# Gated delta-rule linear attention block with MLP and expert mixture

A Trainium2 kernel in raw Bass, and a series of changes to it. Each change is traced through the code, then its result is given.

The kernel runs one stream per engine, over two blocks of 128 tokens and four heads, ordered by named semaphores with explicit counts. PE forms Gram products in PSUM, DVE scales them by `E1` and `E2` into `AT1`, `AT2`, `PT1` and `PT2`, and a five-level doubling over `LEVELS` builds `X` and `XT`, with PE writing `UB` and `XB` and DVE and Act copying them out. The results feed the `f_bank`, `r_bank` and `o_bank` products, which Act and DVE evacuate into `F`, `R2`, `osq` and `og`. Between these steps PE issues `moe_product(e)` into `wp_bank[e]`, Act copies it out in `evac_wp(e)`, and Pool splits it into `wphi` and `wplo` in `split_wp(e)`. The eight banks `B[0]` to `B[7]` are reused under many names, so each new PE writer depends on a count posted by the last reader.

## The inputs

The reference program's inputs, by name, type and shape:

~~~text
x: float32 [1, 256, 256]
ctx_2048: float32 [1, 4096, 512]
mask_BxS2_if0: int32 [1, 4096]
L0_xattn_W_in: float32 [256, 256]
L0_xattn_b_in: float32 [256]
L0_xattn_g_res: float32 [256]
L0_xattn_g_init: float32 [512]
L0_attn_ln1_g: float32 [256]
L0_attn_ln1_b: float32 [256]
L0_attn_ln2_g: float32 [256]
L0_attn_ln2_b: float32 [256]
L0_attn_rms_in_w: float32 [256]
L0_attn_Wq: float32 [256, 256]
L0_attn_Wk: float32 [256, 256]
L0_attn_Wv: float32 [256, 512]
L0_attn_conv_q_w: float32 [256, 4]
L0_attn_conv_k_w: float32 [256, 4]
L0_attn_conv_v_w: float32 [512, 4]
L0_attn_Wa: float32 [256, 4]
L0_attn_dt_bias: float32 [4]
L0_attn_A_log: float32 [4]
L0_attn_Wb: float32 [256, 4]
L0_attn_Wg: float32 [256, 512]
L0_attn_o_norm_w: float32 [128]
L0_attn_Wo: float32 [512, 256]
L0_attn_W2: float32 [256, 256]
L0_attn_b2: float32 [256]
L0_ffn_Wr: float32 [256, 8]
L0_ffn_Wi: float32 [8, 256, 256]
L0_ffn_Wo: float32 [8, 256, 256]
~~~

## The kernel

This version passes the check below. Parts that the changes do not touch are left out, as marked.

~~~python
import concourse.bass as bass
from concourse import mybir
from contextlib import ExitStack
import numpy as np
T, D, P = 256, 256, 128
H, KD, VD, TAPS = 4, 64, 128, 4
E, LENS, CTXD = 8, 4096, 512
NBLK = T // P
LCOL = LENS // P
LN_EPS, RMS_EPS, QK_EPS = 1e-5, 1e-5, 1e-6
QC, KC, VC, GC, ABC, WCOLS = 0, 256, 512, 1024, 1536, 1544
LEVELS = (2, 4, 8, 16, 32)
ATANH = (1 / 15, 1 / 13, 1 / 11, 1 / 9, 1 / 7, 1 / 5, 1 / 3)
CONST = {}
_at = 0
for _name, _width in (("reset", 3 * LCOL), ("tri_lt", P), ("ident", P), ("iota16", 16), ("scol", 2),
                      ("mask_d", 16), ("mask_lt", 16), ("earlier", E * E), ("headones", 2),
                      ("decay", 3 * P), ("tri_le", P), ("tri_gt", P),
                      ("levels", 64 * (1 + len(LEVELS))), ("ident64", 64)):
    CONST[_name] = (_at, _at + _width)
    _at += _width
NFIRST = CONST["decay"][0]
NCONST = _at
G_RES, RMS_W, O_W, CONV, NCOLS = 0, 2, 4, 5, 5 + 8 * TAPS
R_GINIT, R_BIN, R_LN1G, R_LN1B, R_LN2G, R_LN2B, R_DTB, R_ALOG, NROWS = 0, 256, 512, 768, 1024, 1280, 1536, 1540, 1544
def shape_constants():
    c = np.zeros((P, NCONST), np.float32)
    def put(name, a):
        c[:a.shape[0], CONST[name][0]:CONST[name][1]] = a
# ... lines 30 to 37 left out
    L = np.where(lag >= 0, b * a ** np.maximum(lag, 0), 0.0)
# ... lines 39 to 41 left out
    for m in (1,) + LEVELS:
        up = (j[:, None] // m + 1 == j[None] // m) & (j[:, None] // m % 2 == 0)
        masks.append(np.tile(-up.astype(np.float32), (2, 1)))
    put("levels", np.concatenate(masks, 1))
    put("ident64", np.tile(np.eye(64), (2, 1)))
    put("headones", i[:, None] // KD == np.arange(2)[None])
    put("scol", i[:, None] + 1 + P * np.arange(2)[None])
    put("iota16", np.tile(np.arange(16), (P, 1)))
    put("earlier", np.tile((np.arange(E)[None] < np.arange(E)[:, None]).reshape(-1), (P, 1)))
    put("mask_d", np.eye(16))
    put("mask_lt", np.arange(16)[:, None] < np.arange(16)[None])
    put("reset", np.tile((np.arange(3 * LCOL) % LCOL != 0), (P, 1)))
    return c
def program(nc, A_x, A_ctx, A_lens, A_consts, A_cols, A_rows, A_b2, A_win, A_wcat, A_wo, A_w2, A_wr, A_wit, A_fwo, out):
    f32, f32r, bf16, i32 = mybir.dt.float32, mybir.dt.float32r, mybir.dt.bfloat16, mybir.dt.int32
    ALU, ACT, AX = mybir.AluOpType, mybir.ActivationFunctionType, mybir.AxisListType
    ctx = ExitStack()
    with ctx:
        def sb(name, shape, dt=f32):
            return ctx.enter_context(nc.sbuf_tensor(name, shape, dt))
        def sem(name):
            return ctx.enter_context(nc.semaphore(name))
        def sb_twice(name, later, shape, later_dt):
            with nc.sbuf_tensor(name, shape, f32) as first:
                pass
            return first, sb(later, shape, later_dt)
# ... lines 68 to 84 left out
        def C(name, parts=P):
            return consts[0:parts, CONST[name][0]:CONST[name][1]]
        ident = C("ident")
        def level_mask(i, r=slice(0, P)):
            at = CONST["levels"][0] + 64 * i
            return consts[r, at:at + 64].unsqueeze(1).broadcast_to([r.stop - r.start, H, 64])
# ... lines 91 to 166 left out
        X = sb("X", [P, NBLK, H, 64])
        XT = sb("XT", [P, NBLK, H, 64])
        U = sb("U", [P, NBLK, H, 64])
        U128 = sb("U128", [64, NBLK, H, 64])
        XTF = sb("XTF", [P, NBLK, H, P])
        vp = sb("vp", [P, NBLK, H, VD])
        F = sb("F", [P, NBLK, H, VD])
# ... lines 174 to 215 left out
        B = [ctx.enter_context(nc.psum_tensor(f"B{i}", [P, 512], f32)) for i in range(8)]
        names = """ld_x ld_ctx ld_lens ld_consts ld_cols ld_rows ld_b2 ld_win ld_wcat ld_wo ld_w2 ld_wr st_out
# ... lines 218 to 226 left out
            f_ready0 f_ready1 g_masked0 g_masked1 g_ready gate_mm k0_done k1_done kss_done ld_first pool_set
            q0_done q1_done qss_done silu_k silu_q silu_v v01_done v23_done v_copied tap_last0 tap_last1 tap_last2
            tap_last3 conv_k""".split()
        S = {n: sem(n) for n in names}
# ... lines 231 to 237 left out
        EARLY = 3
        wp_bank = (B[6], B[7], B[6], B[5], B[4], B[6], B[4], B[5])
        UB, XB = (B[1], B[6]), (B[7], B[0])
# ... lines 241 to 243 left out
        v_bank = (B[4], B[5])
        f_bank = ((B[7], B[0]), (B[1], B[6]))
        r_bank = (B[1], B[6])
        o_bank = ((B[2], B[3]), (B[4], B[5]))
        turn_bank = (B[7], B[0])
        sum_bank = (B[1], B[6])
# ... lines 250 to 270 left out
        def _(pool):
            n = [0]
            def link(ins):
                ins.then_inc(S["pool_step"], 1)
                n[0] += 1
                pool.wait_ge(S["pool_step"], n[0])
# ... lines 277 to 285 left out
            def split(hi, lo, of):
                link(pool.tensor_scalar(hi, of, 1.0, 0.0, ALU.mult, ALU.add))
                return pool.tensor_tensor(lo, of, hi.bitcast(f32), ALU.subtract)
            def split_wp(e):
                pool.wait_ge(S["wp_ready"], e + 1)
                split(wphi[:, e], wplo[:, e], wp[:, :, e]).then_inc(S["wp_split"], 1)
            pool.wait_ge(S["ld_x"], 16)
# ... lines 293 to 304 left out
            def convolve(tile, i):
                for lag in range(TAPS):
                    c = CONV + TAPS * tile + TAPS - 1 - lag
                    o = cv[:, tile] if lag == 0 else vtap[:, lag - 1, lag:T]
                    mul = pool.tensor_scalar(o, vraw[:, i, 0:T - lag], cols[:, c:c + 1], 0.0, ALU.mult, ALU.add)
                    link(mul)
                    if lag == 0:
                        continue
                    add = pool.tensor_tensor(cv[:, tile, lag:T], cv[:, tile, lag:T], o, ALU.add)
                    if lag < TAPS - 1:
                        link(add)
                add.then_inc(S["conv_pool"], 1)
# ... lines 317 to 320 left out
            pool.tensor_tensor(XT[:, 0], U[:, 0], C("ident64").unsqueeze(1).broadcast_to([P, H, 64]), ALU.add)\
                .then_inc(S["xt_base0"], 1)
            pool.wait_ge(S["v_copied"], 1)
            convolve(6, 0)
            pool.wait_ge(S["conv_pool"], 1)
# ... lines 326 to 328 left out
            for b in range(NBLK):
                pool.wait_ge(S["at_ready"], 4 * (b + 1))
                e = E1[:, :, 0:P] if b == 0 else E2[:]
                pool.tensor_tensor(e, e, C("tri_le").unsqueeze(1).broadcast_to([P, H, P]), ALU.mult)\
                    .then_inc(S["masked_e"], 1)
            pool.wait_ge(S["v_copied"], 2)
            pool.wait_ge(S["conv_pool"], 2)
            convolve(4, 0)
# ... lines 337 to 349 left out
        def _(act):
# ... lines 351 to 356 left out
            act.dma_start(b2row[:], A_b2).then_inc(S["ld_b2"], 16)
            def evac_wp(e):
                act.wait_ge(S["wp_done"], e + 1)
                act.activation(wp[:, :, e], wp_bank[e][:].rearrange("p (m d) -> p m d", m=2), ACT.Copy)\
                    .then_inc(S["wp_ready"], 1)
            act.wait_ge(S["var_a"], 1)
            act.activation(sd[:], mv[:, :, 1], ACT.Sqrt, scale=1.0 + RMS_EPS, bias=eps[:, 1:2]).then_inc(S["sd_a"], 1)
# ... lines 364 to 369 left out
            act.wait_ge(S["ld_cols"], 16)
            act.activation(xT[:, 1], B[1][:, 0:T], ACT.Copy, scale=cols[:, G_RES + 1:G_RES + 2]).then_inc(S["xT1"], 1)
            act.wait_ge(S["var_1"], 1)
            act.activation(sd1[:, 0], mv1[:, :, 1], ACT.Sqrt, bias=eps[:, 0:1]).then_inc(S["sd_b"], 1)
            act.activation(sd1[:, 1], mv1[:, :, 1], ACT.Sqrt, scale=1.0 + LN_EPS, bias=eps[:, 1:2]).then_inc(S["sd_b"], 1)
            evac_wp(0)
            for b in range(NBLK):
                act.wait_ge(S["z_ready"], b + 1)
# ... lines 378 to 381 left out
            for b in range(NBLK):
                act.wait_ge(S["z0_ready"], b + 1)
                act.activation(x1[:, b], B[3 + b][:, 0:D], ACT.Copy).then_inc(S["x1_copied"], 1)
            act.wait_ge(S["hh_turned"], 2)
            act.activation(hT[:, 1], B[1][:, 0:T], ACT.Copy, scale=cols[:, RMS_W + 1:RMS_W + 2]).then_inc(S["hT1"], 1)
            evac_wp(1)
            evac_wp(2)
            act.wait_ge(S["ld_rows"], 16)
            act.activation(expA[:], rows[:, R_ALOG:R_ALOG + H], ACT.Exp).then_inc(S["expA_ready"], 1)
            def last_tap(tile, done):
                act.wait_ge(S[done], 1)
                at = tile_at.get(tile, 0)
                act.activation(cv[:, tile], tile_bank[tile][:, at:at + T], ACT.Copy,
                               scale=cols[:, CONV + TAPS * tile + 3:CONV + TAPS * tile + 4]).then_inc(S[f"tap_last{tile}"], 1)
            def silu(tile, conv, done):
                act.wait_ge(S[conv[0]], conv[1])
                act.activation(sv[:, tile], cv[:, tile], ACT.Silu).then_inc(S[done], 1)
            act.wait_ge(S["ea_ready"], 1)
            act.activation(ex[:], ea[:], ACT.Exp).then_inc(S["exp_a"], 1)
            last_tap(2, "k0_done")
            last_tap(3, "k1_done")
            def silu_gate(b):
                act.wait_ge(S["gate_mm"], b + 1)
                act.activation(sg[:, b].rearrange("p h v -> p (h v)"), gate_bank[b][:], ACT.Silu)\
                    .then_inc(S["gate_done"], 1)
            def copy_v(i, done):
                act.wait_ge(S[done], 1)
                if i == 1:
                    act.wait_ge(S["conv_pool"], 2)
                act.activation(vraw[:].rearrange("p i t -> p (i t)"), B[4][:], ACT.Copy)\
                    .then_inc(S["v_copied"], 1)
            silu_gate(0)
            silu(2, ("conv_k", 1), "silu_k")
            silu(3, ("conv_k", 2), "silu_k")
            silu_gate(1)
            def decay(i, o):
                act.wait_ge(S["decay_mm"], i + 1)
                act.activation(o, decay_bank[i][:].rearrange("p (h t) -> p h t", h=H), ACT.Exp)\
                    .then_inc(S["decay_exp"], 1)
# ... lines 421 to 423 left out
            for b in range(NBLK):
                act.wait_ge(S["a_turned"], b + 1)
                act.activation(Ats[:, b].rearrange("p h t -> p (h t)"), XB[b][:], ACT.Copy).then_inc(S["ats_ready"], 1)
                if b == 0:
                    decay(2, E1[:, :, P:T])
            last_tap(0, "q0_done")
            for level in range(len(LEVELS)):
                for b in range(NBLK):
                    act.wait_ge(S["x_done"], 2 * level + b + 1)
                    if level == len(LEVELS) - 1:
                        act.wait_ge(S["xt64_done"], b + 1)
                    act.activation(X[:, b].rearrange("p h t -> p (h t)"), XB[b][:, 0:256], ACT.Copy)\
                        .then_inc(S["x_ready"], 1)
                if level == 0:
                    last_tap(1, "q1_done")
                if level == 1:
                    act.activation(warm[:], eps[:, 0:1], ACT.Silu)
                    copy_v(1, "v01_done")
                if level == 2:
                    silu(0, ("conv_q", 1), "silu_q")
                    silu(1, ("conv_q", 2), "silu_q")
                    evac_wp(3)
                if level == 3:
                    evac_wp(4)
                    silu(4, ("conv_pool", 3), "silu_v")
                    silu(5, ("conv_pool", 4), "silu_v")
                    silu(6, ("conv_pool", 1), "silu_v")
                    silu(7, ("conv_pool", 2), "silu_v")
            act.wait_ge(S["pool_set"], 2)
            for b in range(NBLK):
                act.wait_ge(S["xt64_ready"], b + 1)
                for i in range(2):
                    r = slice(64 * i, 64 * i + 64)
                    ins = act.activation(XTF[r, b, :, r], XT[r, b], ACT.Copy)
                ins.then_inc(S["xtf_diag"], 1)
            def square_o(b):
                for p_ in range(2):
                    act.wait_ge(S["o_done"], 2 * b + p_ + 1)
                    act.activation(osq[:, b, 2 * p_:2 * p_ + 2].rearrange("p h v -> p (h v)"),
                                   o_bank[b][p_][:, 0:256], ACT.Square).then_inc(S["osq_ready"], 1)
            for b in range(NBLK):
                act.wait_ge(S["f_done"], 2 * b + 1)
                act.activation(F[:, b, 0:2].rearrange("p h v -> p (h v)"), f_bank[b][0][:, 0:256], ACT.Copy)\
                    .then_inc(S["f_ready0"], 1)
                if b == 0:
                    act.activation(warm[:], eps[:, 0:1], ACT.Sqrt)
                    square_o(0)
            for b in range(NBLK):
                if b == 1:
                    square_o(1)
                act.wait_ge(S["oms_ready"], b + 1)
                act.activation(osd[:, b], omv[:, b], ACT.Sqrt).then_inc(S["sd_o"], 1)
            evac_wp(5)
            for b in range(NBLK):
                act.wait_ge(S["og_turned"], b + 1)
                act.activation(ogT[:, b].rearrange("p h t -> p (h t)"), turn_bank[b][:], ACT.Copy,
                               scale=cols[:, O_W:O_W + 1]).then_inc(S["ogt_ready"], 1)
            for b in range(NBLK):
# ... lines 482 to 484 left out
            act.wait_ge(S["h2_turned"], 2)
            act.activation(h2T[:, 1], turn_bank[1][:, 0:T], ACT.Copy).then_inc(S["h2t1"], 1)
            for b in range(NBLK):
                act.wait_ge(S["w2_done"], b + 1)
                act.activation(ge[:, b], sum_bank[b][:, 0:D], ACT.Gelu).then_inc(S["gelu_ready"], 1)
            act.activation(warm[:], eps[:, 0:1], ACT.Exp)
            evac_wp(6)
            evac_wp(7)
            act.wait_ge(S["x3_turned"], 2)
            act.activation(x3hi[:, 1], turn_bank[1][:, 0:T], ACT.Copy).then_inc(S["x3t1"], 1)
            act.wait_ge(S["lsh_ready"], 1)
            act.activation(pe_[:], lsh[:], ACT.Exp).then_inc(S["pe_ready"], 1)
        @block.tensor
        def _(pe):
            mm = pe.matmul
            def turn(src, banks, ready, done):
                for k in range(2):
                    for b in range(NBLK):
                        if k == 0:
                            pe.wait_ge(S[ready], b + 1)
                        ins = pe.transpose(banks[k][:, b * P:(b + 1) * P], src[:, b, k * P:(k + 1) * P], ident)
                    ins.then_inc(S[done], 1)
            def moe_product(e, halves=(0, 1)):
                pe.wait_ge(ld_moe[e // 2], 32)
                if e == 2:
                    pe.wait_ge(S["wp_ready"], 1)
                for m in halves:
                    for k in range(2):
                        ins = mm(wp_bank[e][:, m * D:(m + 1) * D], wit[:, e, k, m * P:(m + 1) * P], fwo[:, e, k],
                                 start=(k == 0), stop=(k == 1))
                if m == 1:
                    ins.then_inc(S["wp_done"], 1)
# ... lines 517 to 543 left out
            for b in range(NBLK):
                for k in range(2):
                    ins = mm(B[3 + b][:, 0:D], gT[:, k, b * P:(b + 1) * P], dep[:, k], start=False, stop=(k == 1))
                ins.then_inc(S["x1_done"], 1)
            moe_product(0)
            moe_product(1)
            moe_product(2, (0,))
            turn(hh, (B[0], B[1]), "hh_ready", "hh_turned")
            moe_product(2, (1,))
            pe.wait_ge(S["hT0"], 1)
            pe.wait_ge(S["hT1"], 1)
# ... lines 555 to 560 left out
            def project(tile):
                at, c = tile_at.get(tile, 0), tile_col[tile]
                for k in range(2):
                    ins = mm(tile_bank[tile][:, at:at + T], wcat[:, k, c:c + P], hT[:, k], start=(k == 0), stop=(k == 1))
                return ins
# ... lines 566 to 568 left out
            for b in range(NBLK):
                if b == 1:
                    pe.wait_ge(S["wp_ready"], 2)
                for k in range(2):
                    ins = mm(gate_bank[b][:], hT[:, k, b * P:(b + 1) * P], wcat[:, k, GC:GC + H * VD],
                             start=(k == 0), stop=(k == 1))
                ins.then_inc(S["gate_mm"], 1)
            def squares(sq, col, done):
                for b in range(NBLK):
                    for i in range(2):
                        at = col + H * b + 2 * i
                        ins = mm(small[:, at:at + 2], sq[:, i, b * P:(b + 1) * P], C("headones"), start=True, stop=True)
                ins.then_inc(S[done], 1)
            def gram(a0, done, parities=(0, 1)):
                for odd in parities:
                    r = slice(64 * odd, 64 * odd + 64)
                    for blk in range(NBLK):
                        for i in range(2):
                            at, t = (2 * blk + i) * P, slice(blk * P, (blk + 1) * P)
                            ins = mm(gram_bank[odd][:, at:at + P], sv[r, 2 + i, t], sv[r, a0 + i, t],
                                     start=True, stop=True)
                    ins.then_inc(S[done], 1)
            def cross_gram(a0, done):
                for odd in range(2):
                    r = slice(64 * odd, 64 * odd + 64)
                    for i in range(2):
                        ins = mm(cross_bank[odd][:, i * P:(i + 1) * P], sv[r, 2 + i, 0:P], sv[r, a0 + i, P:T],
                                 start=True, stop=True)
                    ins.then_inc(S[done], 1)
            pe.wait_ge(S["silu_k"], 2)
            gram(2, "kk_done")
            pe.wait_ge(S["g_masked0"], 1)
            mm(decay_bank[0][:], C("tri_gt"), gM[:, 0].rearrange("p h t -> p (h t)"), start=True, stop=True)\
# ... lines 602 to 610 left out
            def turn_a(b):
                pe.wait_ge(S["at_ready"], 4 * (b + 1))
                if b == 0:
                    pe.wait_ge(S["gate_done"], 2)
                for h in range(H):
                    src = AT1[:, h, 0:P] if b == 0 else AT2[:, h]
                    ins = pe.transpose(XB[b][:, h * P:(h + 1) * P], src, ident)
                ins.then_inc(S["a_turned"], 1)
            turn_a(0)
            pe.wait_ge(S["wp_ready"], 3)
            mm(decay_bank[2][:], C("tri_gt"), g[:, 0].unsqueeze(2).broadcast_to([P, H, P]), start=True, stop=False)
            mm(decay_bank[2][:], ones[:], gM[:, 1].rearrange("p h t -> p (h t)"), start=False, stop=True)\
                .then_inc(S["decay_mm"], 1)
            turn_a(1)
            pe.wait_ge(S["kse_ready"], 1)
            pe.wait_ge(S["v_copied"], 1)
            cross_gram(2, "kk_done")
            def tiles64(b, fn):
                for h in range(H):
                    for i in range(2):
                        ins = fn(h, slice(64 * i, 64 * i + 64))
                return ins
            def double_u(level, b):
                if level == 0:
                    pe.wait_ge(S["ats_ready"], b + 1)
                    pe.wait_ge(S[f"xt_base{b}"], 1)
                else:
                    pe.wait_ge(S["xt_ready"], 2 * (level - 1) + b + 1)
                tiles64(b, lambda h, r: mm(UB[b][r, 64 * h:64 * h + 64], Ats[r, b, h, r], XT[r, b, h],
                                           start=True, stop=True)).then_inc(S["u_done"], 1)
            def double_x(level, b):
                pe.wait_ge(S["u_ready"], 2 * level + b + 1)
                tiles64(b, lambda h, r: mm(XB[b][r, 64 * h:64 * h + 64], U[r, b, h], X[r, b, h],
                                           start=False, stop=True, skip_group_check=True))\
                    .then_inc(S["x_done"], 1)
            def turn_v(b):
                pe.wait_ge(S["wp_ready"], 5)
                pe.wait_ge(S["silu_v"], 4)
                if b == 1:
                    pe.wait_ge(S["qe_ready"], 1)
                for h in range(H):
                    ins = pe.transpose(v_bank[b][:, h * P:(h + 1) * P], sv[:, 4 + h, b * P:(b + 1) * P], ident)
                ins.then_inc(S["v_turned"], 1)
            for level in range(len(LEVELS)):
                for b in range(NBLK):
                    double_u(level, b)
                    if level == 0:
                        pe.wait_ge(S[f"x_base{b}"], 1)
                        mm(XB[b][:, 0:256], ident, X[:, b].rearrange("p h t -> p (h t)"), start=True, stop=True,
                           skip_group_check=True)
                if level == 0:
                    project(0).then_inc(S["q0_done"], 1)
                if level == 1:
                    pe.wait_ge(S["at_ready"], 12)
                    project(4)
                if level == 2:
                    moe_product(3, (0,))
                if level == 3:
                    pe.wait_ge(S["v_copied"], 2)
                    moe_product(4, (0,))
                if level == 4:
                    turn_v(0)
                for b in range(NBLK):
                    double_x(level, b)
                    if level == len(LEVELS) - 1:
                        tiles64(b, lambda h, r: mm(UB[b][r, 256 + 64 * h:256 + 64 * h + 64], X[r, b, h], U[r, b, h],
                                                   start=True, stop=True)).then_inc(S["xt64_done"], 1)
                if level == 0:
                    project(1).then_inc(S["q1_done"], 1)
                if level == 1:
                    project(5).then_inc(S["v01_done"], 1)
                if level == 2:
                    moe_product(3, (1,))
                if level == 3:
                    pe.wait_ge(S["silu_q"], 2)
                    gram(0, "qk_done", (0,))
                    moe_product(4, (1,))
                    pe.wait_ge(S["qsq_ready"], 2)
                    pe.wait_ge(S["wp_ready"], 4)
                    squares(qsq, 24, "qss_done")
                if level == 4:
                    turn_v(1)
                    gram(0, "qk_done", (1,))
            for b in range(NBLK):
                pe.wait_ge(S["xt64_ready"], b + 1)
                for h in range(H):
                    ins = mm(UB[b][0:64, 64 * h:64 * h + 64], Ats[64:P, b, h, 0:64], XT[64:P, b, h],
                             start=True, stop=True)
                ins.then_inc(S["u128_done"], 1)
            for b in range(NBLK):
                pe.wait_ge(S["u128_ready"], b + 1)
                pe.wait_ge(S["x_ready"], 2 * len(LEVELS) - 1 + b)
                for h in range(H):
                    ins = mm(UB[b][0:64, 256 + 64 * h:256 + 64 * h + 64], X[0:64, b, h], U128[:, b, h],
                             start=True, stop=True)
                ins.then_inc(S["xt128_done"], 1)
            def heads(banks, p_, lhs, rhs, start=True, stop=True):
                for i in range(2):
                    h = 2 * p_ + i
                    ins = mm(banks[p_][:, i * VD:(i + 1) * VD], lhs(h), rhs[:, h], start=start, stop=stop,
                             skip_group_check=True)
                return ins
            pe.wait_ge(S["xt128_ready"], 1)
            pe.wait_ge(S["xtf_diag"], 1)
            pe.wait_ge(S["x_ready"], 2 * len(LEVELS))
            pe.wait_ge(S["vp_ready"], 1)
            for p_ in range(2):
                heads(f_bank[0], p_, lambda h: XTF[:, 0, h], vp[:, 0]).then_inc(S["f_done"], 1)
            pe.wait_ge(S["vp_ready"], 2)
            cross_gram(0, "qk_done")
            pe.wait_ge(S["xt128_ready"], 2)
            for p_ in range(2):
                pe.wait_ge(S[f"f_ready{p_}"], 1)
                heads(r_bank, p_, lambda h: AT1[:, h, P:T], F[:, 0]).then_inc(S["r_done"], 1)
            pe.wait_ge(S["pt_ready"], 8)
            for p_ in range(2):
                heads(o_bank[0], p_, lambda h: PT1[:, h, 0:P], F[:, 0]).then_inc(S["o_done"], 1)
            pe.wait_ge(S["xtf_diag"], 2)
            pe.wait_ge(S["xt128_ready"], 2)
            for p_ in range(2):
                pe.wait_ge(S["r_ready"], p_ + 1)
                heads(f_bank[1], p_, lambda h: XTF[:, 1, h], R2).then_inc(S["f_done"], 1)
            pe.wait_ge(S["pt_ready"], 12)
            for p_ in range(2):
                pe.wait_ge(S[f"f_ready{p_}"], 2)
                for i in range(2):
                    h = 2 * p_ + i
                    o = o_bank[1][p_][:, i * VD:(i + 1) * VD]
                    mm(o, PT1[:, h, P:T], F[:, 0, h], start=True, stop=False, skip_group_check=True)
                    ins = mm(o, PT2[:, h], F[:, 1, h], start=False, stop=True, skip_group_check=True)
                ins.then_inc(S["o_done"], 1)
            moe_product(5)
            for b in range(NBLK):
                if b == 1:
                    pe.wait_ge(S["wp_ready"], 6)
                mm(sum_bank[b][:, 0:D], ident, y[:, b], start=True, stop=False)
            for b in range(NBLK):
# ... lines 748 to 757 left out
            def add_b2(b):
                pe.wait_ge(S["base_ready"], b + 1)
                mm(sum_bank[b][:, 0:D], ones[0:1, :], b2row[:], start=True, stop=False)
# ... lines 761 to 768 left out
            for b in range(NBLK):
                for k in range(2):
                    ins = mm(sum_bank[b][:, 0:D], h2T[:, k, b * P:(b + 1) * P], w2[:, k], start=False, stop=(k == 1))
                ins.then_inc(S["w2_done"], 1)
            moe_product(6)
            moe_product(7)
            turn(x3, turn_bank, "x3_ready", "x3_turned")
            pe.wait_ge(S["x3t0"], 1)
            pe.wait_ge(S["x3t1"], 1)
            def expert_pair(b, pair, x, wts, start=False, stop=False):
                for k in range(2):
                    ins = mm(moe_bank[pair][:].rearrange("p (e d) -> p e d", e=2), x[:, k, b * P:(b + 1) * P],
                             wts[:, 2 * pair:2 * pair + 2, k], start=(start and k == 0), stop=(stop and k == 1))
                return ins
            for b in range(NBLK):
                for pair in range(E // 2):
# ... lines 785 to 790 left out
                    if b == 0 and pair == 0:
                        pe.wait_ge(S["wr_split"], 1)
                        pe.wait_ge(S["wp_ready"], 8)
                        pe.wait_ge(S["x3_lo"], 2)
                        for c in range(NBLK):
# ... lines 796 to 803 left out
        def _(dve):
            n = [0]
            def mark(ins):
                ins.then_inc(S["dve_step"], 1)
                n[0] += 1
                return n[0]
            def need(k):
                dve.wait_ge(S["dve_step"], k)
            def link(ins):
                need(mark(ins))
# ... lines 814 to 860 left out
            link(ts(pos_lo[:], pos[:], 15, None, ALU.bitwise_and))
            for oh, p_ in ((oh_hi, pos_hi), (oh_lo, pos_lo)):
                tt(oh[:], p_[:].unsqueeze(2).broadcast_to([P, LCOL, 16]),
                   C("iota16").unsqueeze(1).broadcast_to([P, LCOL, 16]), ALU.is_equal).then_inc(S["onehots_ready"], 1)
            dve.wait_ge(S["sd_ctx"], 1)
# ... lines 866 to 918 left out
            tap_at = {}
            def tap(tile, lag, done=None):
                if lag == 1:
                    dve.wait_ge(S[f"tap_last{tile}"], 1)
                else:
                    need(tap_at[tile])
                c, at = CONV + TAPS * tile + TAPS - 1 - lag, tile_at.get(tile, 0)
                ins = stt(cv[:, tile, lag:T], tile_bank[tile][:, at:at + T - lag], cols[:, c:c + 1], cv[:, tile, lag:T],
                          ALU.mult, ALU.add)
                if lag < TAPS - 1:
                    tap_at[tile] = mark(ins)
                else:
                    ins.then_inc(S[done], 1)
            dve.wait_ge(S["exp_a"], 1)
            k = mark(ts(sp[:, 0], ex[:, :, 0:H], 2.0, None, ALU.add))
# ... lines 934 to 952 left out
            need(k)
            for i in range(3, len(ATANH)):
                link(stt(poly[:, i], poly[:, i - 1], ATANH[i], sp[:, 3], ALU.add, ALU.mult))
            link(stt(poly[:, 7], poly[:, 6], 1.0, sp[:, 2], ALU.add, ALU.mult))
            link(stt(sp[:, 5], poly[:, 7], 2.0, sp[:, 4], ALU.mult, ALU.add))
            dve.wait_ge(S["expA_ready"], 1)
            stt(g[:], sp[:, 5], -1.0, expA[:].unsqueeze(1).broadcast_to([P, NBLK, H]), ALU.mult, ALU.mult)\
                .then_inc(S["g_ready"], 1)
            dve.wait_ge(S["g_ready"], 1)
            tt(gM[:, 0], C("tri_le").unsqueeze(1).broadcast_to([P, H, P]),
               g[:, 0].unsqueeze(2).broadcast_to([P, H, P]), ALU.mult).then_inc(S["g_masked0"], 1)
            dve.wait_ge(S["kss_done"], 1)
            ts(kse[:], small[:, 16:24].rearrange("p (b h) -> p b h", b=NBLK), QK_EPS, None, ALU.add)\
                .then_inc(S["kse_ready"], 1)
            dve.wait_ge(S["kse_ready"], 1)
            link(stt(cden[:], ex[:, :, H:2 * H], 1.0, kse[:], ALU.add, ALU.mult))
            link(dve.reciprocal(cfac[:], cden[:]))
            def scale_gram(blk, done, o, ready):
                if blk == 0:
                    dve.wait_ge(S[done], 2)
                for h in range(H):
                    at = (2 * blk + h // 2) * P
                    stt(o[:, h, 0:P], gram_bank[h % 2][:, at:at + P], cfac[:, blk, h:h + 1],
                        (E1, E2)[blk][:, h, 0:P], ALU.mult, ALU.mult).then_inc(S[ready], 1)
            def scale_cross(done, o, ready):
                dve.wait_ge(S[done], 4)
                for h in range(H):
                    at = h // 2 * P
                    stt(o[:, h, P:T], cross_bank[h % 2][:, at:at + P], cfac[:, 0, h:h + 1],
                        E1[:, h, P:T], ALU.mult, ALU.mult).then_inc(S[ready], 1)
            for b in range(NBLK):
                dve.wait_ge(S["decay_exp"], b + 1)
                scale_gram(b, "kk_done", (AT1, AT2)[b], "at_ready")
            dve.wait_ge(S["at_ready"], 8)
            for i in range(2):
# ... lines 988 to 992 left out
            for b in range(NBLK):
                dve.wait_ge(S[f"xt_base{b}"], 1)
                dve.transpose(X[:, b].rearrange("p h t -> p (h t)"),
                              XT[:, b].rearrange("p h t -> p (h t)")).then_inc(S[f"x_base{b}"], 1)
            def turned_v(b):
                dve.wait_ge(S["v_turned"], b + 1)
                tt(vp[:, b], v_bank[b][:].rearrange("p (h v) -> p h v", h=H),
                   ksr[:, b].unsqueeze(2).broadcast_to([P, H, VD]), ALU.mult).then_inc(S["vp_ready"], 1)
            for level in range(len(LEVELS)):
                last = level == len(LEVELS) - 1
                for b in range(NBLK):
                    dve.wait_ge(S["u_done"], 2 * level + b + 1)
# ... lines 1005 to 1012 left out
                    scale_cross("kk_done", AT1, "at_ready")
                if level == 1:
                    for lag in (1, 2):
                        tap(0, lag)
                        tap(1, lag)
                if level == 2:
                    tap(0, 3, "conv_q")
                    tap(1, 3, "conv_q")
                if level == 3:
                    for i in range(2):
                        dve.wait_ge(S["silu_q"], i + 1)
                        tt(qsq[:, i], sv[:, i], sv[:, i], ALU.mult).then_inc(S["qsq_ready"], 1)
                if last:
                    dve.wait_ge(S["ksr_ready"], 1)
                    turned_v(0)
                    dve.wait_ge(S["qss_done"], 1)
                    ts(qe[:], small[:, 24:32].rearrange("p (b h) -> p b h", b=NBLK), QK_EPS, QK_EPS * KD, ALU.add,
                       ALU.mult).then_inc(S["qe_ready"], 1)
                for b in range(NBLK):
                    if not last:
                        dve.wait_ge(S["x_ready"], 2 * level + b + 1)
                        dve.transpose(XT[:, b].rearrange("p h t -> p (h t)"),
                                      X[:, b].rearrange("p h t -> p (h t)")).then_inc(S["xt_ready"], 1)
                    else:
                        dve.wait_ge(S["xt64_done"], b + 1)
                        for i in range(2):
                            r = slice(64 * i, 64 * i + 32)
                            ins = dve.tensor_copy(XT[r, b, :, 32:64],
                                                  UB[b][r, 256:512].rearrange("p (h t) -> p h t", h=H)[:, :, 32:64])
                        ins.then_inc(S["xt64_ready"], 1)
            for b in range(NBLK):
                dve.wait_ge(S["u128_done"], b + 1)
                ts(U128[:, b], UB[b][0:64, 0:256].rearrange("p (h t) -> p h t", h=H), -1.0, None, ALU.mult)\
                    .then_inc(S["u128_ready"], 1)
            turned_v(1)
            for b in range(NBLK):
                dve.wait_ge(S["xt128_done"], b + 1)
                dve.tensor_copy(XTF[0:64, b, :, 64:P], UB[b][0:64, 256:512].rearrange("p (h t) -> p h t", h=H))\
                    .then_inc(S["xt128_ready"], 1)
            def copy_f(b):
                dve.wait_ge(S["f_done"], 2 * b + 2)
                dve.tensor_copy(F[:, b, 2:4].rearrange("p h v -> p (h v)"), f_bank[b][1][:, 0:256])\
                    .then_inc(S["f_ready1"], 1)
            dve.wait_ge(S["masked_e"], 2)
            scale_gram(0, "qk_done", PT1, "pt_ready")
            copy_f(0)
            scale_gram(1, "qk_done", PT2, "pt_ready")
            dve.wait_ge(S["vp_ready"], 2)
            for p_ in range(2):
                dve.wait_ge(S["r_done"], p_ + 1)
                tt(R2[:, 2 * p_:2 * p_ + 2], vp[:, 1, 2 * p_:2 * p_ + 2],
                   r_bank[p_][:, 0:256].rearrange("p (h v) -> p h v", h=2), ALU.subtract).then_inc(S["r_ready"], 1)
            scale_cross("qk_done", PT1, "pt_ready")
            copy_f(1)
            dve.wait_ge(S["qe_ready"], 1)
            dve.wait_ge(S["gate_done"], 2)
            for b in range(NBLK):
                dve.wait_ge(S["osq_ready"], 2 * (b + 1))
                link(dve.tensor_reduce(oms[:, b], osq[:, b], AX.X, ALU.add))
                stt(omv[:, b], oms[:, b], 1.0 / VD, qe[:, b], ALU.mult, ALU.add).then_inc(S["oms_ready"], 1)
                dve.wait_ge(S["sd_o"], b + 1)
                link(dve.reciprocal(ors[:, b], osd[:, b]))
                for h in range(H):
                    stt(og[:, b, h], o_bank[b][h // 2][:, h % 2 * VD:(h % 2 + 1) * VD], ors[:, b, h:h + 1], sg[:, b, h],
                        ALU.mult, ALU.mult).then_inc(S["og_ready"], 1)
            for b in range(NBLK):
# ... lines 1079 to 1108 left out
            def over(a):
                return a.unsqueeze(2).broadcast_to([P, NBLK, E])
# ... lines 1111 to 1142 left out
def kernel(**inputs):
# ... lines 1144 to 1148 left out
    def tiles(m, n):
        return _np.ascontiguousarray(m.reshape(n, P, -1).transpose(1, 0, 2))
    def columns(v, n):
        return v.reshape(n, P).T
    def taps(m, n):
        return m.reshape(n, P, TAPS).transpose(1, 0, 2).reshape(P, n * TAPS)
# ... lines 1155 to 1175 left out
    args = [nc.dram_tensor(f"in_{k}", v.shape, _mybir.dt.from_np(v.dtype), kind="ExternalInput").ap()
            for k, v in arrays.items()]
    args.append(nc.dram_tensor("out_0", (T, D), _mybir.dt.float32, kind="ExternalOutput").ap())
# ... lines 1179 to 1182 left out
~~~

## The check

Each version is built for the chip and then run in the instruction-level simulator with its race detector on. The run must end, and the outputs must be finite and agree with the reference within bounds. A version can fail by a data race (a PSUM bank conflict among them), a semaphore race, a deadlock, NaN or inf, wrong values, a read of memory that it has not written, or a refusal by the build. The simulator fills memory that was never written with NaN and refuses most reads of bytes that still belong to an earlier tile.

## Change 1, to the kernel above

~~~diff
--- before.py
+++ after.py
@@ -462,9 +462,10 @@
                     act.activation(osq[:, b, 2 * p_:2 * p_ + 2].rearrange("p h v -> p (h v)"),
                                    o_bank[b][p_][:, 0:256], ACT.Square).then_inc(S["osq_ready"], 1)
             for b in range(NBLK):
-                act.wait_ge(S["f_done"], 2 * b + 1)
-                act.activation(F[:, b, 0:2].rearrange("p h v -> p (h v)"), f_bank[b][0][:, 0:256], ACT.Copy)\
-                    .then_inc(S["f_ready0"], 1)
+                for p_ in range(2):
+                    act.wait_ge(S["f_done"], 2 * b + p_ + 1)
+                    act.activation(F[:, b, 2 * p_:2 * p_ + 2].rearrange("p h v -> p (h v)"),
+                                   f_bank[b][p_][:, 0:256], ACT.Copy).then_inc(S[f"f_ready{p_}"], 1)
                 if b == 0:
                     act.activation(warm[:], eps[:, 0:1], ACT.Sqrt)
                     square_o(0)
@@ -690,13 +691,13 @@
                     squares(qsq, 24, "qss_done")
                 if level == 4:
                     turn_v(1)
-                    gram(0, "qk_done", (1,))
             for b in range(NBLK):
                 pe.wait_ge(S["xt64_ready"], b + 1)
                 for h in range(H):
                     ins = mm(UB[b][0:64, 64 * h:64 * h + 64], Ats[64:P, b, h, 0:64], XT[64:P, b, h],
                              start=True, stop=True)
                 ins.then_inc(S["u128_done"], 1)
+            gram(0, "qk_done", (1,))
             for b in range(NBLK):
                 pe.wait_ge(S["u128_ready"], b + 1)
                 pe.wait_ge(S["x_ready"], 2 * len(LEVELS) - 1 + b)
@@ -716,20 +717,20 @@
             pe.wait_ge(S["vp_ready"], 1)
             for p_ in range(2):
                 heads(f_bank[0], p_, lambda h: XTF[:, 0, h], vp[:, 0]).then_inc(S["f_done"], 1)
-            pe.wait_ge(S["vp_ready"], 2)
-            cross_gram(0, "qk_done")
             pe.wait_ge(S["xt128_ready"], 2)
             for p_ in range(2):
                 pe.wait_ge(S[f"f_ready{p_}"], 1)
                 heads(r_bank, p_, lambda h: AT1[:, h, P:T], F[:, 0]).then_inc(S["r_done"], 1)
-            pe.wait_ge(S["pt_ready"], 8)
-            for p_ in range(2):
-                heads(o_bank[0], p_, lambda h: PT1[:, h, 0:P], F[:, 0]).then_inc(S["o_done"], 1)
+            pe.wait_ge(S["vp_ready"], 2)
+            cross_gram(0, "qk_done")
             pe.wait_ge(S["xtf_diag"], 2)
             pe.wait_ge(S["xt128_ready"], 2)
             for p_ in range(2):
                 pe.wait_ge(S["r_ready"], p_ + 1)
                 heads(f_bank[1], p_, lambda h: XTF[:, 1, h], R2).then_inc(S["f_done"], 1)
+            pe.wait_ge(S["pt_ready"], 8)
+            for p_ in range(2):
+                heads(o_bank[0], p_, lambda h: PT1[:, h, 0:P], F[:, 0]).then_inc(S["o_done"], 1)
             pe.wait_ge(S["pt_ready"], 12)
             for p_ in range(2):
                 pe.wait_ge(S[f"f_ready{p_}"], 2)
@@ -967,10 +968,9 @@
             dve.wait_ge(S["kse_ready"], 1)
             link(stt(cden[:], ex[:, :, H:2 * H], 1.0, kse[:], ALU.add, ALU.mult))
             link(dve.reciprocal(cfac[:], cden[:]))
-            def scale_gram(blk, done, o, ready):
-                if blk == 0:
-                    dve.wait_ge(S[done], 2)
-                for h in range(H):
+            def scale_gram(blk, done, o, ready, parities=(0, 1)):
+                dve.wait_ge(S[done], parities[-1] + 1)
+                for h in range(parities[0], H, 3 - len(parities)):
                     at = (2 * blk + h // 2) * P
                     stt(o[:, h, 0:P], gram_bank[h % 2][:, at:at + P], cfac[:, blk, h:h + 1],
                         (E1, E2)[blk][:, h, 0:P], ALU.mult, ALU.mult).then_inc(S[ready], 1)
@@ -1022,6 +1022,7 @@
                     for i in range(2):
                         dve.wait_ge(S["silu_q"], i + 1)
                         tt(qsq[:, i], sv[:, i], sv[:, i], ALU.mult).then_inc(S["qsq_ready"], 1)
+                    dve.wait_ge(S["masked_e"], 2)
                 if last:
                     dve.wait_ge(S["ksr_ready"], 1)
                     turned_v(0)
@@ -1040,30 +1041,26 @@
                             ins = dve.tensor_copy(XT[r, b, :, 32:64],
                                                   UB[b][r, 256:512].rearrange("p (h t) -> p h t", h=H)[:, :, 32:64])
                         ins.then_inc(S["xt64_ready"], 1)
+                if level == 3:
+                    for blk in range(NBLK):
+                        scale_gram(blk, "qk_done", (PT1, PT2)[blk], "pt_ready", (0,))
             for b in range(NBLK):
                 dve.wait_ge(S["u128_done"], b + 1)
                 ts(U128[:, b], UB[b][0:64, 0:256].rearrange("p (h t) -> p h t", h=H), -1.0, None, ALU.mult)\
                     .then_inc(S["u128_ready"], 1)
-            turned_v(1)
             for b in range(NBLK):
                 dve.wait_ge(S["xt128_done"], b + 1)
                 dve.tensor_copy(XTF[0:64, b, :, 64:P], UB[b][0:64, 256:512].rearrange("p (h t) -> p h t", h=H))\
                     .then_inc(S["xt128_ready"], 1)
-            def copy_f(b):
-                dve.wait_ge(S["f_done"], 2 * b + 2)
-                dve.tensor_copy(F[:, b, 2:4].rearrange("p h v -> p (h v)"), f_bank[b][1][:, 0:256])\
-                    .then_inc(S["f_ready1"], 1)
-            dve.wait_ge(S["masked_e"], 2)
-            scale_gram(0, "qk_done", PT1, "pt_ready")
-            copy_f(0)
-            scale_gram(1, "qk_done", PT2, "pt_ready")
+            turned_v(1)
+            scale_gram(0, "qk_done", PT1, "pt_ready", (1,))
             dve.wait_ge(S["vp_ready"], 2)
             for p_ in range(2):
                 dve.wait_ge(S["r_done"], p_ + 1)
                 tt(R2[:, 2 * p_:2 * p_ + 2], vp[:, 1, 2 * p_:2 * p_ + 2],
                    r_bank[p_][:, 0:256].rearrange("p (h v) -> p h v", h=2), ALU.subtract).then_inc(S["r_ready"], 1)
+            scale_gram(1, "qk_done", PT2, "pt_ready", (1,))
             scale_cross("qk_done", PT1, "pt_ready")
-            copy_f(1)
             dve.wait_ge(S["qe_ready"], 1)
             dve.wait_ge(S["gate_done"], 2)
             for b in range(NBLK):
~~~

The change splits the F evacuation per bank on Act, splits `scale_gram` by parity with even heads read at level 3, and reorders odd `gram`, `cross_gram`, `turned_v(1)` and the `o_bank[0]` products. Two things are to be checked: whether `pt_ready` at 8 implies every `gram_bank` read and the `PT1` blocks used are done, and whether the reordered waits among PE, Act and DVE form no cycle.

`scale_gram` raises `pt_ready` once per head. With `(0,)` it visits heads 0 and 2 of both blocks at level 3, after `masked_e` 2, which makes 4. Heads 1 and 3 of `PT1` make 6, those of `PT2` make 8, and `scale_cross` brings 12. The Trainium skill's page "PSUM — Partial Sum Buffer" states that VectorE's queue is strict FIFO and that an update attached to an engine instruction fires on its completion. So 8 covers all eight `gram_bank` reads and all four heads of `PT1[:, h, 0:P]`.

DVE's odd heads wait `qk_done` 2, posted by a `gram` that has no wait of its own. `R2` waits `r_done` 2; PE's `r_bank` products need `xt128_ready` 2, already posted by DVE, and each `f_ready{p_}` at 1, which Act posts on `f_done` 1 and 2.

Act then holds in `square_o(0)` for `o_done` 2. Up to there PE needs `vp_ready` 2, `r_ready` 2 and `pt_ready` 8, all from DVE and none behind Act. `cross_gram` has made `qk_done` 4, so 12 follows, and `f_done` 4 frees the second F copies. No wait closes a cycle.

Verdict: it passes the check.

Result: the version passed the check.

## Change 2, on top of change 1

~~~diff
--- before.py
+++ after.py
@@ -467,6 +467,7 @@
                     act.activation(F[:, b, 2 * p_:2 * p_ + 2].rearrange("p h v -> p (h v)"),
                                    f_bank[b][p_][:, 0:256], ACT.Copy).then_inc(S[f"f_ready{p_}"], 1)
                 if b == 0:
+                    evac_wp(4)
                     act.activation(warm[:], eps[:, 0:1], ACT.Sqrt)
                     square_o(0)
             for b in range(NBLK):
@@ -645,7 +646,7 @@
                                            start=False, stop=True, skip_group_check=True))\
                     .then_inc(S["x_done"], 1)
             def turn_v(b):
-                pe.wait_ge(S["wp_ready"], 5)
+                pe.wait_ge(S["v_copied"], 2)
                 pe.wait_ge(S["silu_v"], 4)
                 if b == 1:
                     pe.wait_ge(S["qe_ready"], 1)
@@ -666,9 +667,6 @@
                     project(4)
                 if level == 2:
                     moe_product(3, (0,))
-                if level == 3:
-                    pe.wait_ge(S["v_copied"], 2)
-                    moe_product(4, (0,))
                 if level == 4:
                     turn_v(0)
                 for b in range(NBLK):
@@ -685,7 +683,6 @@
                 if level == 3:
                     pe.wait_ge(S["silu_q"], 2)
                     gram(0, "qk_done", (0,))
-                    moe_product(4, (1,))
                     pe.wait_ge(S["qsq_ready"], 2)
                     pe.wait_ge(S["wp_ready"], 4)
                     squares(qsq, 24, "qss_done")
@@ -717,11 +714,13 @@
             pe.wait_ge(S["vp_ready"], 1)
             for p_ in range(2):
                 heads(f_bank[0], p_, lambda h: XTF[:, 0, h], vp[:, 0]).then_inc(S["f_done"], 1)
+            moe_product(4)
             pe.wait_ge(S["xt128_ready"], 2)
             for p_ in range(2):
                 pe.wait_ge(S[f"f_ready{p_}"], 1)
                 heads(r_bank, p_, lambda h: AT1[:, h, P:T], F[:, 0]).then_inc(S["r_done"], 1)
             pe.wait_ge(S["vp_ready"], 2)
+            pe.wait_ge(S["wp_ready"], 5)
             cross_gram(0, "qk_done")
             pe.wait_ge(S["xtf_diag"], 2)
             pe.wait_ge(S["xt128_ready"], 2)
~~~

The change moves `moe_product(4)` behind the `f_bank[0]` products, adds an `evac_wp(4)` after the first F copies, and changes the waits of `turn_v` and `cross_gram`. Two things are to be checked: whether `wp_done` can reach the count that each `evac_wp(4)` call on Act awaits when Act arrives there, and whether each `wp_ready` threshold matches the evacuations that precede it.

`wp_done` gains one per product, on its half `m == 1`. Products 0 to 3 make 4, and the fifth increment now belongs to `moe_product(4)` behind the `f_bank[0]` products. Act calls `evac_wp(4)` twice, each time waiting `wp_done` 5: under `if level == 3`, in front of the four `silu(..., "silu_v")` calls, and again after the F copies of block 0.

At the first call the count is 4, so Act stops with `silu_v` at 0. PE goes on to level 4 and enters `turn_v(0)`; `v_copied` 2 was posted at level 1, but `silu_v` 4 is missing. `v_turned` stays 0 and DVE holds in `turned_v(0)`. `moe_product(4)` stands later in PE's stream, so `wp_done` cannot leave 4: Act waits for PE's fifth product, and PE waits for Act's `silu`.

The `wp_ready` thresholds hide a second fault. Two calls would make 6 before `evac_wp(5)`, so PE's wait for 6 before `sum_bank[1]`, which is `B[6]`, would not stand for product 5 in that bank. The circle at level 4 comes earlier in the streams.

Verdict: it deadlocks.

Result: the version deadlocked.

~~~text
DeadlockException: Deadlock detected!
simulate(): machine quiescent with 69 timeline(s) still parked — deadlock:
  core 0 I-1250: parked on SemWait { wait: SyncWait { sync_type: semaphore, id: 179, ant_name: Some("v_turned"), wait_mode: sem_ge_imm, wait_value: Some(1), wait_reg: None }, receive_overhead_ns: 7 }
  core 0 I-1252: parked on DeviceAcquire { device: Engine { engine: DVE, component: WAIT_STAGE }, role: OTHER, parts: DeviceParts { mask: 65535, mode: 0 } }
  core 0 I-1254: parked on DeviceAcquire { device: Engine { engine: DVE, component: WAIT_STAGE }, role: OTHER, parts: DeviceParts { mask: 65535, mode: 0 } }
  core 0 I-1255: parked on DeviceAcquire { device: Engine { engine: DVE, component: WAIT_STAGE }, role: OTHER, parts: DeviceParts { mask: 65535, mode: 0 } }
[cut]
~~~

## Change 3, on top of change 1

~~~diff
--- before.py
+++ after.py
@@ -444,7 +444,6 @@
                     silu(1, ("conv_q", 2), "silu_q")
                     evac_wp(3)
                 if level == 3:
-                    evac_wp(4)
                     silu(4, ("conv_pool", 3), "silu_v")
                     silu(5, ("conv_pool", 4), "silu_v")
                     silu(6, ("conv_pool", 1), "silu_v")
@@ -467,6 +466,7 @@
                     act.activation(F[:, b, 2 * p_:2 * p_ + 2].rearrange("p h v -> p (h v)"),
                                    f_bank[b][p_][:, 0:256], ACT.Copy).then_inc(S[f"f_ready{p_}"], 1)
                 if b == 0:
+                    evac_wp(4)
                     act.activation(warm[:], eps[:, 0:1], ACT.Sqrt)
                     square_o(0)
             for b in range(NBLK):
@@ -645,7 +645,7 @@
                                            start=False, stop=True, skip_group_check=True))\
                     .then_inc(S["x_done"], 1)
             def turn_v(b):
-                pe.wait_ge(S["wp_ready"], 5)
+                pe.wait_ge(S["v_copied"], 2)
                 pe.wait_ge(S["silu_v"], 4)
                 if b == 1:
                     pe.wait_ge(S["qe_ready"], 1)
@@ -666,9 +666,6 @@
                     project(4)
                 if level == 2:
                     moe_product(3, (0,))
-                if level == 3:
-                    pe.wait_ge(S["v_copied"], 2)
-                    moe_product(4, (0,))
                 if level == 4:
                     turn_v(0)
                 for b in range(NBLK):
@@ -685,7 +682,6 @@
                 if level == 3:
                     pe.wait_ge(S["silu_q"], 2)
                     gram(0, "qk_done", (0,))
-                    moe_product(4, (1,))
                     pe.wait_ge(S["qsq_ready"], 2)
                     pe.wait_ge(S["wp_ready"], 4)
                     squares(qsq, 24, "qss_done")
@@ -717,20 +713,19 @@
             pe.wait_ge(S["vp_ready"], 1)
             for p_ in range(2):
                 heads(f_bank[0], p_, lambda h: XTF[:, 0, h], vp[:, 0]).then_inc(S["f_done"], 1)
+            moe_product(4)
             pe.wait_ge(S["xt128_ready"], 2)
             for p_ in range(2):
                 pe.wait_ge(S[f"f_ready{p_}"], 1)
                 heads(r_bank, p_, lambda h: AT1[:, h, P:T], F[:, 0]).then_inc(S["r_done"], 1)
-            pe.wait_ge(S["vp_ready"], 2)
-            cross_gram(0, "qk_done")
+            pe.wait_ge(S["pt_ready"], 8)
+            for p_ in range(2):
+                heads(o_bank[0], p_, lambda h: PT1[:, h, 0:P], F[:, 0]).then_inc(S["o_done"], 1)
             pe.wait_ge(S["xtf_diag"], 2)
             pe.wait_ge(S["xt128_ready"], 2)
             for p_ in range(2):
                 pe.wait_ge(S["r_ready"], p_ + 1)
                 heads(f_bank[1], p_, lambda h: XTF[:, 1, h], R2).then_inc(S["f_done"], 1)
-            pe.wait_ge(S["pt_ready"], 8)
-            for p_ in range(2):
-                heads(o_bank[0], p_, lambda h: PT1[:, h, 0:P], F[:, 0]).then_inc(S["o_done"], 1)
             pe.wait_ge(S["pt_ready"], 12)
             for p_ in range(2):
                 pe.wait_ge(S[f"f_ready{p_}"], 2)
~~~

The change moves `moe_product(4)` and `evac_wp(4)` behind the `f_bank[0]` work, makes `turn_v` wait on `v_copied`, and puts the `o_bank[0]` products where `cross_gram(0, "qk_done")` stood. Two things are to be checked: whether `B[4]` is evacuated by `evac_wp(4)` before its next writer, and whether `qk_done` reaches the count that `scale_cross` awaits.

`moe_product(4)` writes `wp_bank[4]`, which is `B[4]`, after PE's wait for `vp_ready` 1, so `turned_v(0)` has read `v_bank[0]`. Act reaches `evac_wp(4)` after the block 0 F copies, and PE supplies `wp_done` 5 with no further signal from Act. The next writer of `B[4]` is `o_bank[1][0]`, behind `f_ready0` 2. Act posts that in the block 1 copies, after `evac_wp(4)` on its FIFO queue. This place holds.

`qk_done` is raised once by `gram(0, "qk_done", (0,))`, once by `gram(0, "qk_done", (1,))` and twice by `cross_gram(0, "qk_done")`. The diff deletes the last call and puts the `o_bank[0]` products in its place. The total is 2, while `scale_cross("qk_done", PT1, "pt_ready")` begins with `dve.wait_ge(S[done], 4)`.

DVE gets there with `pt_ready` at 4 + 2 + 2 = 8 and stays. PE passes its wait for 8, issues `o_bank[0]` and `f_bank[1]`, then waits for 12, whose last four increments lie inside `scale_cross`. Act finishes both F copies and waits `oms_ready` 1, which DVE issues after `scale_cross`. No remaining instruction raises `qk_done`.

Verdict: it deadlocks.

Result: the version deadlocked.

~~~text
DeadlockException: Deadlock detected!
simulate(): machine quiescent with 31 timeline(s) still parked — deadlock:
  core 0 I-1273: parked on SemWait { wait: SyncWait { sync_type: semaphore, id: 181, ant_name: Some("qk_done"), wait_mode: sem_ge_imm, wait_value: Some(4), wait_reg: None }, receive_overhead_ns: 7 }
  core 0 I-1274: parked on DeviceAcquire { device: Engine { engine: DVE, component: WAIT_STAGE }, role: OTHER, parts: DeviceParts { mask: 65535, mode: 0 } }
  core 0 I-1275: parked on DeviceAcquire { device: Engine { engine: DVE, component: WAIT_STAGE }, role: OTHER, parts: DeviceParts { mask: 65535, mode: 0 } }
  core 0 I-1276: parked on DeviceAcquire { device: Engine { engine: DVE, component: WAIT_STAGE }, role: OTHER, parts: DeviceParts { mask: 65535, mode: 0 } }
[cut]
~~~

## Change 4, on top of change 1

~~~diff
--- before.py
+++ after.py
@@ -444,7 +444,6 @@
                     silu(1, ("conv_q", 2), "silu_q")
                     evac_wp(3)
                 if level == 3:
-                    evac_wp(4)
                     silu(4, ("conv_pool", 3), "silu_v")
                     silu(5, ("conv_pool", 4), "silu_v")
                     silu(6, ("conv_pool", 1), "silu_v")
@@ -467,6 +466,7 @@
                     act.activation(F[:, b, 2 * p_:2 * p_ + 2].rearrange("p h v -> p (h v)"),
                                    f_bank[b][p_][:, 0:256], ACT.Copy).then_inc(S[f"f_ready{p_}"], 1)
                 if b == 0:
+                    evac_wp(4)
                     act.activation(warm[:], eps[:, 0:1], ACT.Sqrt)
                     square_o(0)
             for b in range(NBLK):
@@ -645,7 +645,7 @@
                                            start=False, stop=True, skip_group_check=True))\
                     .then_inc(S["x_done"], 1)
             def turn_v(b):
-                pe.wait_ge(S["wp_ready"], 5)
+                pe.wait_ge(S["v_copied"], 2)
                 pe.wait_ge(S["silu_v"], 4)
                 if b == 1:
                     pe.wait_ge(S["qe_ready"], 1)
@@ -666,9 +666,6 @@
                     project(4)
                 if level == 2:
                     moe_product(3, (0,))
-                if level == 3:
-                    pe.wait_ge(S["v_copied"], 2)
-                    moe_product(4, (0,))
                 if level == 4:
                     turn_v(0)
                 for b in range(NBLK):
@@ -685,7 +682,6 @@
                 if level == 3:
                     pe.wait_ge(S["silu_q"], 2)
                     gram(0, "qk_done", (0,))
-                    moe_product(4, (1,))
                     pe.wait_ge(S["qsq_ready"], 2)
                     pe.wait_ge(S["wp_ready"], 4)
                     squares(qsq, 24, "qss_done")
@@ -717,11 +713,13 @@
             pe.wait_ge(S["vp_ready"], 1)
             for p_ in range(2):
                 heads(f_bank[0], p_, lambda h: XTF[:, 0, h], vp[:, 0]).then_inc(S["f_done"], 1)
+            moe_product(4)
             pe.wait_ge(S["xt128_ready"], 2)
             for p_ in range(2):
                 pe.wait_ge(S[f"f_ready{p_}"], 1)
                 heads(r_bank, p_, lambda h: AT1[:, h, P:T], F[:, 0]).then_inc(S["r_done"], 1)
             pe.wait_ge(S["vp_ready"], 2)
+            pe.wait_ge(S["wp_ready"], 5)
             cross_gram(0, "qk_done")
             pe.wait_ge(S["xtf_diag"], 2)
             pe.wait_ge(S["xt128_ready"], 2)
~~~

The change moves `moe_product(4)` and its `evac_wp(4)` from level 3 to after the `f_bank[0]` products, makes `turn_v` wait on `v_copied`, and adds a `wp_ready` wait before `cross_gram`. Two things are to be checked: whether `B[4]` and `B[5]` are read out before each new writer, and whether `wp_done` reaches 5 without needing anything Act does after `evac_wp(4)`.

`B[4]` passes through a chain. `copy_v(1, "v01_done")` reads it and posts `v_copied` 2, which `turn_v` awaits before writing `v_bank[0]`. `turned_v(0)` reads that and posts `vp_ready` 1, which PE awaits before `f_bank[0]` and so before `moe_product(4)` writes `wp_bank[4]`. `evac_wp(4)` posts `wp_ready` 5, awaited before `cross_gram`; `o_bank[1]` writes `B[4]` and `B[5]` only after `pt_ready` 12. In `B[5]`, product 3 is read by `evac_wp(3)`; PE waits `wp_ready` 4 in front of `squares` at level 3, ahead of `turn_v(1)`. `vp_ready` 2 then covers the read of `v_bank[1]`.

Products 0 to 3 give `wp_done` 4, and `moe_product(4)` gives 5. The product stands directly behind the two `f_bank[0]` increments, which need `xt128_ready` 1 and `vp_ready` 1 from DVE, and `xtf_diag` 1 and `x_ready` 10, both of which Act posts before its F copies. Its own wait is on the weight load.

Act therefore meets `wp_done` 5 with nothing owed to PE, and posts `wp_ready` 5 before stopping in `square_o(0)`. Each product has one evacuation, so the later counts still match.

Verdict: it passes the check.

Result: the version passed the check.

## Change 5, on top of change 1

~~~diff
--- before.py
+++ after.py
@@ -1041,9 +1041,6 @@
                             ins = dve.tensor_copy(XT[r, b, :, 32:64],
                                                   UB[b][r, 256:512].rearrange("p (h t) -> p h t", h=H)[:, :, 32:64])
                         ins.then_inc(S["xt64_ready"], 1)
-                if level == 3:
-                    for blk in range(NBLK):
-                        scale_gram(blk, "qk_done", (PT1, PT2)[blk], "pt_ready", (0,))
             for b in range(NBLK):
                 dve.wait_ge(S["u128_done"], b + 1)
                 ts(U128[:, b], UB[b][0:64, 0:256].rearrange("p (h t) -> p h t", h=H), -1.0, None, ALU.mult)\
~~~

The change removes the level 3 loop in which DVE calls `scale_gram` for the even heads into `PT1` and `PT2`. Two things are to be checked: whether every head of `PT1` and `PT2` that PE multiplies has been written, and whether `pt_ready` reaches the 8 and the 12 that PE awaits before the `o_bank` products.

`PT1[:, h, 0:P]` is written only by `scale_gram` on block 0. The call that remains passes `(1,)`, so its loop is `range(1, 4, 2)`: heads 1 and 3. `scale_cross` visits all four heads but writes `o[:, h, P:T]`. With the level 3 loop gone, heads 0 and 2 of `PT1[:, h, 0:P]` have no writer, and neither have heads 0 and 2 of `PT2`.

`pt_ready` does not keep PE away from them. The two odd-head calls give 2 + 2 = 4 and `scale_cross` gives 4 more, so the total is 8. `scale_cross` can run: even `gram`, odd `gram` and `cross_gram(0, "qk_done")` make `qk_done` 4, all issued by PE ahead of its wait for `pt_ready` 8. PE passes that wait and issues `heads(o_bank[0], p_, lambda h: PT1[:, h, 0:P], F[:, 0])`; its first operand is head 0, which holds memory never written.

A second fault lies behind it: `pe.wait_ge(S["pt_ready"], 12)` would never be met with 8 increments. That wait follows the `o_bank[0]` products, so the unwritten read comes first.

Verdict: it reads memory that it has not written, or goes out of bounds.

Result: the version read memory that it had not written, or went out of bounds.

~~~text
RuntimeError: Attempt to read data for sbuf tensor PT1 (id: 99) accessed memory that's uninitialized
~~~

## Change 6, to the kernel above

~~~diff
--- before.py
+++ after.py
@@ -967,10 +967,9 @@
             dve.wait_ge(S["kse_ready"], 1)
             link(stt(cden[:], ex[:, :, H:2 * H], 1.0, kse[:], ALU.add, ALU.mult))
             link(dve.reciprocal(cfac[:], cden[:]))
-            def scale_gram(blk, done, o, ready):
-                if blk == 0:
-                    dve.wait_ge(S[done], 2)
-                for h in range(H):
+            def scale_gram(blk, done, o, ready, parities=(0, 1)):
+                dve.wait_ge(S[done], parities[-1] + 1)
+                for h in range(parities[0], H, 3 - len(parities)):
                     at = (2 * blk + h // 2) * P
                     stt(o[:, h, 0:P], gram_bank[h % 2][:, at:at + P], cfac[:, blk, h:h + 1],
                         (E1, E2)[blk][:, h, 0:P], ALU.mult, ALU.mult).then_inc(S[ready], 1)
@@ -1022,6 +1021,7 @@
                     for i in range(2):
                         dve.wait_ge(S["silu_q"], i + 1)
                         tt(qsq[:, i], sv[:, i], sv[:, i], ALU.mult).then_inc(S["qsq_ready"], 1)
+                    dve.wait_ge(S["masked_e"], 2)
                 if last:
                     dve.wait_ge(S["ksr_ready"], 1)
                     turned_v(0)
~~~

The change gives `scale_gram` a `parities` argument that sets its wait and its head loop, and adds a DVE wait on `masked_e` at level 3. Two things are to be checked: whether the existing calls, with default parities, still visit every head after a sufficient count of `done`, and whether `masked_e` can reach 2 without work that DVE issues after the new wait.

Every call keeps the default `(0, 1)`, so `scale_gram` waits `S[done]` for `parities[-1] + 1`, which is 2, and loops over `range(0, 4, 1)`, all four heads. `gram(2, "kk_done")` posts one increment per parity, 2 in total. For `qk_done`, the even `gram` at level 3 and the odd one at level 4 make 2, before `cross_gram` adds two more. Block 1 now repeats the wait on a count already reached, and `pt_ready` still gains 4 per call.

Pool raises `masked_e` after `at_ready` 4 and 8. Those eight increments come from DVE's two `kk_done` calls, ahead of the level loop. Pool's earlier wait, `v_copied` 1, is met: DVE has passed `scale_cross` at level 0 on `kk_done` 4, and PE issues that `cross_gram` only after `v_copied` 1.

DVE has also passed `x_ready` 6 at level 2. Act posts it after `copy_v(1, "v01_done")`, which waits `conv_pool` 2, so Pool's first two convolutions are done. The masks stand before `convolve(4, 0)` and need nothing that DVE issues behind the new wait.

Verdict: it passes the check.

Result: the version passed the check.

## Change 7, on top of change 4

~~~diff
--- before.py
+++ after.py
@@ -687,13 +687,13 @@
                     squares(qsq, 24, "qss_done")
                 if level == 4:
                     turn_v(1)
+                    gram(0, "qk_done", (1,))
             for b in range(NBLK):
                 pe.wait_ge(S["xt64_ready"], b + 1)
                 for h in range(H):
                     ins = mm(UB[b][0:64, 64 * h:64 * h + 64], Ats[64:P, b, h, 0:64], XT[64:P, b, h],
                              start=True, stop=True)
                 ins.then_inc(S["u128_done"], 1)
-            gram(0, "qk_done", (1,))
             for b in range(NBLK):
                 pe.wait_ge(S["u128_ready"], b + 1)
                 pe.wait_ge(S["x_ready"], 2 * len(LEVELS) - 1 + b)
~~~

The change moves the odd-head `gram(0, "qk_done", (1,))` from after the `u128_done` products back into level 4, behind `turn_v(1)`. Two things are to be checked: whether earlier contents of `gram_bank[1]` have all been read when it is written there, and whether each `qk_done` count awaited by `scale_gram` and `scale_cross` still stands for the product they read.

Under that name, `gram_bank[1]` last held the odd parity of `gram(2, "kk_done")`. DVE reads it in the two `kk_done` calls of `scale_gram`, which raise `at_ready` to 8, and PE waits for 8 in `turn_a(1)` and for 12 at level 1. Both stand far ahead of level 4. The operands are ready as well: PE waited `silu_k` 2 before the first `gram` and `silu_q` 2 at level 3. The table of Gram banks is left out, but `silu_q` 2 also follows `conv_q` 2, so a projection of tile 0 or 1 placed in that bank since then has been read. DVE's even-head reads at level 3 use `gram_bank[0]`, which the `(1,)` call does not write.

`qk_done` is raised by the even `gram` at level 3, by the odd `gram` at level 4 and twice by `cross_gram`. The Trainium skill's page "TensorE: Matmul & The Clock Gate" states that matmuls complete in program order, so the counts mean even 1, odd 2 and cross 4. `scale_gram` waits 1 for `(0,)` and 2 for `(1,)`, and `scale_cross` waits 4.

The moved call contains no wait. PE therefore still reaches the `u128_done` products on `xt64_ready` alone, and `o_bank[0]`, which is `B[2]` and `B[3]`, stays behind `pt_ready` 8, which counts all eight Gram reads.

Verdict: it passes the check.

Result: the version passed the check.
